# A change to a kernel

A Trainium2 kernel in raw Bass. Each change is traced through the code before it is run; then its result is given, and at the end why.

## The inputs

The reference program's inputs, by name, type and shape:

~~~text
L0_attn_x: float32 [8, 256, 128]
L0_attn_Wq: float32 [1024, 128]
L0_attn_Wk: float32 [1024, 128]
L0_attn_Wv: float32 [2048, 128]
L0_attn_Wb: float32 [16, 128]
L0_attn_Wa: float32 [16, 128]
L0_attn_A_log: float32 [16]
L0_attn_dt_bias: float32 [16]
L0_attn_Wo: float32 [128, 2048]
L0_attn_conv_q: float32 [1024, 4]
L0_attn_conv_k: float32 [1024, 4]
L0_attn_conv_v: float32 [2048, 4]
L0_ffn_weight: float32 [128, 128]
L1_attn_wq: float32 [128, 128]
L1_attn_wk: float32 [32, 128]
L1_attn_wv: float32 [32, 128]
L1_attn_wo: float32 [128, 128]
L1_ffn_Wr: float32 [8, 128]
L1_ffn_Wg: float32 [8, 512, 128]
L1_ffn_Wu: float32 [8, 512, 128]
L1_ffn_Wd: float32 [8, 128, 512]
~~~

## The kernel

This version passes the check below. Parts that the changes do not touch are left out, as marked.

~~~python
import concourse.bass as bass
from concourse import mybir
from contextlib import ExitStack
F32 = mybir.dt.float32
BF16 = mybir.dt.bfloat16
ALU = mybir.AluOpType
ACT = mybir.ActivationFunctionType
AX = mybir.AxisListType
NB, T, D = 8, 256, 128
H, DK, DV = 16, 64, 128
NE, DFF = 8, 512
NP = NB // 2
NT = 16
GH = 2
NG = H // GH
NJ = GH * 4
NN = NP * NG
RK = 10
LAG = 9
# ... lines 20 to 22 left out
def program(nc, x_d, wqkv_d, conv_d, wab_d, gate_d, wo_d, sgn_d, awq_d, awk_d, awv_d, awo_d,
            wr_d, wg_d, wu_d, wd_d, acst_d, ident_d, bmask_d, emask_d, lmask_d, sel_d, reset_d, tri_d, out_d):
    with ExitStack() as ctx:
# ... lines 26 to 29 left out
        bank = [ctx.enter_context(nc.psum_tensor(f"bank{i}", [128, 512], F32)) for i in range(8)]
        X = sb("X", [128, NT, 128])
# ... lines 32 to 77 left out
        xT = sb("xnT", [128, 3, 512])
# ... lines 79 to 85 left out
        sgn = sb("sgn", [128, 128])
# ... lines 87 to 115 left out
        (l_x, l_id, l_wq, l_cv, l_wab, l_gate, l_sel, l_em, l_idp, l_lm, l_rs, l_wo, l_ac, l_sgn) = (
            sem(f"l_{n}") for n in ("x", "id", "wq", "cv", "wab", "gate", "sel", "em", "idp", "lm", "rs", "wo", "ac", "sgn"))
# ... lines 118 to 121 left out
        s_nst, s_nag, s_nvar, s_nrs, s_nxn, s_ntr, s_nxT = (
            sem(f"s_n{n}") for n in ("st", "ag", "var", "rs", "xn", "tr", "xT"))
        s_kproj, s_kcopy, s_ktap, s_kconv, s_ktanh, s_kfin, s_ksq, s_ksel = (
            sem(f"s_k{n}") for n in ("proj", "copy", "tap", "conv", "tanh", "fin", "sq", "sel"))
        s_vproj, s_vcopy, s_vtap, s_vconv, s_vtanh, s_vfin, s_vtr, s_vV = (
            sem(f"s_v{n}") for n in ("proj", "copy", "tap", "conv", "tanh", "fin", "tr", "V"))
        s_gab, s_gd, s_ga, s_gn, s_gl, s_gs = (sem(f"s_g{n}") for n in ("ab", "d", "a", "n", "l", "s"))
        s_ge, s_gk, s_exp, s_am = (sem(f"s_{n}") for n in ("ge", "gk", "exp", "am"))
        s_bi, s_su, s_tt, s_i0, s_iy, s_ix, s_ia, s_ip, s_ib, s_ic, s_in, s_id, s_yfd, s_yfo, s_yfc = (
            sem(f"s_{n}") for n in ("bi", "su", "tt", "i0", "iy", "ix", "ia", "ip", "ib", "ic", "in", "id", "yfd", "yfo", "yfc"))
        s_bo = [sem(f"s_bo{a}") for a in range(4)]
        s_u1p, s_u1, s_v2p, s_v2, s_u2p, s_u2 = (sem(f"s_{n}") for n in ("u1p", "u1", "v2p", "v2", "u2p", "u2"))
        s_o, s_osq, s_ot, s_ms, s_mt, s_r1, s_r2, s_wo, s_x = (
            sem(f"s_{n}") for n in ("o", "osq", "ot", "ms", "mt", "r1", "r2", "wo", "x"))
        s_sgn, s_sgp, s_sgx = sem("s_sgn"), sem("s_sgp"), sem("s_sgx")
# ... lines 137 to 140 left out
        s_de, s_dx, s_dv, s_dr, s_dc, s_et, s_ec, s_eo, s_ex = (
            sem(f"s_{n}") for n in ("de", "dx", "dv", "dr", "dc", "et", "ec", "eo", "ex"))
# ... lines 143 to 150 left out
        def mask(lv, q):
            return lmask[q, lv:lv + 1, :].to_broadcast([q.stop - q.start, NJ, 64])
        def N4(n):
            return AMt[:, n % 3].rearrange("p h b (c n) -> p (h b) c n", c=3)
# ... lines 155 to 162 stand in the diff
                NORMS.append(("ex", j // 2 - 1, 2 * j - 4, 4, xT[:, (j // 2) % 2, :]))
# ... lines 164 to 169 stand in the diff
        NS_SET = 14
        NSU = 29
        NK0 = 2 * LAG
        block = ctx.enter_context(nc.Block())
        @block.sync
        def _(e):
            e.dma_start(X[:, :, :], x_d.rearrange("b (c p) d -> p (b c) d", p=128)).then_inc(l_x, 16)
# ... lines 177 to 188 left out
            e.dma_start(sgn[:, :], sgn_d).then_inc(l_sgn, 16)
            e.wait_ge(s_set, NS_SET)
            def rows(n):
                p, g, sl = n // NG, n % NG, n % 2
# ... lines 193 to 203 left out
            def blocks(n):
# ... lines 205 to 210 left out
                if n:
                    e.wait_ge(s_tt, n)
# ... lines 213 to 222 stand in the diff
            e.dma_start(awv, awv_d).then_inc(l_aw, 16)
            e.dma_start(awo, awo_d).then_inc(l_aw, 16)
# ... lines 225 to 229 left out
            e.wait_ge(s_vproj, 2 * NN)
            e.dma_start(wd, wd_d).then_inc(l_wd, 16)
            for t in range(NT):
                p, k = t // 4, t % 4
                e.wait_ge(s_xe, 4 * (NE * p + NE - 1) + k + 1)
                e.dma_start(out_d[t // 2, (t % 2) * 128:(t % 2) * 128 + 128, :], X[:, t, :]).then_inc(s_out, 16)
            e.wait_ge(s_out, 16 * NT)
        @block.tensor
        def _(e):
            def norm(key, b, free, value):
                i = NI[key]
                _, _, _, w, _ = NORMS[i]
                e.wait_ge(s_nxn, i + 1)
                e.wait_ge(free, value)
                if i:
                    e.wait_ge(s_nxT, i)
# ... lines 246 to 258 stand in the diff
                    e.wait_ge(s_vV, 2 * g - 1 + t % 2)
                ct = ct_of(t)
                e.matmul(bank[0][:, :], wqkv[:, ct * 128:(ct + 1) * 128], xT[:, p % 3, :],
                         start=True, stop=True).then_inc(s_kproj, 1)
            def ksel(t):
                i8, kq, p = (t // 2) % 8, t % 2, t // 16
                rows = bank[7][32 + 32 * kq:48 + 32 * kq, :]
                if p and i8 == 0:
                    e.wait_ge(s_gn, 2 * p)
# ... lines 268 to 277 stand in the diff
                n, hh = v // 2, v % 2
                ct = 16 + v % 16
                if hh:
                    e.wait_ge(s_vtap, v)
                else:
# ... lines 283 to 288 stand in the diff
                n, hh = v // 2, v % 2
                if hh:
                    e.wait_ge(s_vV, v)
                    if n + 1 + LAG < NN:
# ... lines 293 to 300 stand in the diff
                ins.then_inc(s_vtr, 1)
            def spans(i):
                return [(i, 0, 0, 512)] if i < 2 else [(0, 128, 0, 256), (1, 128, 256, 256)]
            def decay(n, i, hh):
# ... lines 305 to 317 left out
            def gram(n, i):
# ... lines 319 to 331 left out
                return N4(n)[64 * q:64 * q + 64, j // 2, j % 2, a:a + 64]
            def fill(k):
# ... lines 334 to 342 stand in the diff
                    for q in range(2):
                        pq = slice(64 * q, 64 * q + 64)
                        ins = e.matmul(bank[4][pq, j * 64:j * 64 + 64], block_of(n, j, q, 64 * q), XP[pq, j, :],
                                       start=True, stop=True)
                ins.then_inc(s_ia, 1)
            def inv_b(n, lv):
                if n and lv == 0:
                    e.wait_ge(s_yfo, n)
                e.wait_ge(s_ip, 2 * n + lv + 1)
# ... lines 352 to 355 left out
                if lv == 1:
# ... lines 357 to 360 left out
            def inv_c(n):
                e.wait_ge(s_id, n + 1)
                for j in range(NJ):
                    ins = e.matmul(bank[4][64:128, j * 64:j * 64 + 64], block_of(n, j, 0, 64), XP[0:64, j, :],
                                   start=True, stop=True)
                ins.then_inc(s_ic, 1)
            def inv_d(n):
                e.wait_ge(s_in, n + 1)
                for j in range(NJ):
                    ins = e.matmul(bank[5][0:64, j * 64:j * 64 + 64], PP[64:128, j, :], YP[64:128, j, :],
                                   start=True, stop=True)
                ins.then_inc(s_yfd, 1)
            def solve1(n):
# ... lines 374 to 376 left out
                e.wait_ge(s_yfo, n + 1)
                e.wait_ge(s_yfc, 2 * n + 2)
                e.wait_ge(s_vV, 2 * n + 2)
# ... lines 380 to 383 left out
            def solve2(n):
                AM = AMt[:, n % 3]
                e.wait_ge(s_u1, n + 1)
                for k in range(2 * GH):
                    ins = e.matmul(bank[6][:, k * 128:(k + 1) * 128], AM[:, k // 2, k % 2, 128:256],
                                   U[:, k // 2, 2 * (k % 2), :], start=True, stop=True)
                ins.then_inc(s_v2p, 1)
            def solve3(n):
                V = Vt[:, n % 4]
                e.wait_ge(s_v2, n + 1)
                for k in range(2 * GH):
                    ins = e.matmul(bank[6][:, k * 128:(k + 1) * 128], YF[:, 2 * k + 1, :], V[:, k // 2, 2 * (k % 2) + 1, :],
                                   start=True, stop=True)
                ins.then_inc(s_u2p, 1)
# ... lines 398 to 410 left out
            def squares(n):
                e.wait_ge(s_ot, 2 * n + 2)
                qv = flat(qb[:, :, :]).rearrange("p (x a i) -> p x a i", a=4, i=32)
                for a in range(4):
                    ins = e.matmul(bank[6][32 * a:32 * a + 32, 0:256].rearrange("p (x i) -> p x i", i=32), ones[:, :], qv[:, :, a, :],
                                   start=True, stop=True)
# ... lines 417 to 425 stand in the diff
                else:
                    e.wait_ge(s_x, 8 * n + 4)
                h = (n % NG) * GH + hh
                for k in range(4):
# ... lines 430 to 435 stand in the diff
            for w in (l_wq, l_sel, l_wab, l_wo):
                e.wait_ge(w, 16)
            for t in range(NK0):
                if t == 10:
                    gates(0)
                kproj(t)
                if t >= 2:
                    ksel(t - 2)
                fill(3)
                if t == 2 * NG - 1:
                    norm(("l0", 1), bank[0], s_ktap, 2 * NG)
            ksel(NK0 - 2)
            ksel(NK0 - 1)
# ... lines 449 to 510 stand in the diff
                x = xT[:, 2, 256 * (j % 2):256 * (j % 2) + 256]
                if i == 0:
                    if j == 0:
                        norm(("at", j), bank[5], s_amk, 1)
                    else:
                        norm(("at", j), bank[5], s_ex, j)
                elif i == 1:
# ... lines 518 to 521 left out
                    e.wait_ge(s_nxT, NI["at", j] + 1)
# ... lines 523 to 528 left out
                elif i < 6:
# ... lines 530 to 614 left out
            def router(p):
                x = xT[:, (p + 1) % 2, :]
                e.wait_ge(s_nxT, NI["ex", p] + 1)
                if p == 0:
                    e.wait_ge(s_sgx, NP)
# ... lines 620 to 624 left out
            def gu(p, ex, jj):
                x = xT[:, (p + 1) % 2, :]
                f = 32 * p + 4 * ex + jj
                if p == 0 and jj == 0 and ex % 2 == 0:
                    e.wait_ge(l_gu[ex], 16)
                    e.wait_ge(l_gu[ex + 1], 16)
                if f >= 2:
                    e.wait_ge(s_rg, f - 1)
                e.matmul(bank[f % 2][:, :], wg[:, ex, jj * 128:(jj + 1) * 128], x, start=True, stop=True).then_inc(s_g, 1)
                if f >= 2:
                    e.wait_ge(s_h, f - 1)
                e.matmul(bank[2 + f % 2][:, :], wu[:, ex, jj * 128:(jj + 1) * 128], x, start=True, stop=True).then_inc(s_u, 1)
# ... lines 637 to 651 left out
            for j in range(10):
                has_a, has_e, p = j < 8, j >= 2, j // 2 - 1
                for i in range(40):
                    if has_e and i == 0 and j % 2 == 0:
                        norm(("ex", p), bank[5], s_ex, j)
# ... lines 657 to 663 left out
                    if 0 <= k < 32:
                        ex = 4 * (j % 2) + k // 8
                        if k % 2 == 0:
                            gu(p, ex, (k % 8) // 2)
                        elif ex:
                            down(p, ex - 1, (k % 8) // 2)
# ... lines 670 to 674 left out
        def _(e):
            def norm(key):
# ... lines 677 to 684 stand in the diff
                    e.wait_ge(s_kfin, t - 1)
                e.activation(ky[:, t % 2, :, 3:259], bank[0][:, :].rearrange("p (b t) -> p b t", b=2), ACT.Copy).then_inc(s_kcopy, 1)
                if t >= NK0:
                    e.wait_ge(s_ksel, t - 1)
                e.activation(kc[:, t % 2, :], bank[0][:, :], ACT.Copy, scale=conv[:, ct_of(t), 3:4]).then_inc(s_ktap, 1)
            def ktanh(t):
                e.wait_ge(s_kconv, 3 * t + 3)
                e.activation(ky[:, t % 2, :, 3:259], kc[:, t % 2, :].rearrange("p (b t) -> p b t", b=2), ACT.Tanh).then_inc(s_ktanh, 1)
# ... lines 693 to 697 left out
            def vcopy(v):
# ... lines 699 to 701 left out
                e.activation(vy[:, v % 2, :, 3:259], bank[0][:, :].rearrange("p (b t) -> p b t", b=2), ACT.Copy).then_inc(s_vcopy, 1)
# ... lines 703 to 706 left out
                e.activation(vc[:, v % 2, :], bank[0][:, :], ACT.Copy, scale=conv[:, 16 + v % 16, 3:4]).then_inc(s_vtap, 1)
            def vtanh(v):
                e.wait_ge(s_vconv, 3 * v + 3)
                e.activation(vy[:, v % 2, :, 3:259], vc[:, v % 2, :].rearrange("p (b t) -> p b t", b=2), ACT.Tanh).then_inc(s_vtanh, 1)
            def vV(v):
                n, hh = v // 2, v % 2
                e.wait_ge(s_vtr, v + 1)
# ... lines 714 to 720 stand in the diff
                e.activation(G[1], G[0], ACT.Abs).then_inc(s_ga, 1)
                e.wait_ge(s_ga, a + 1)
# ... lines 723 to 728 stand in the diff
                e.activation(G[1], G[1], ACT.Ln, bias=cst[32:48, 0:1]).then_inc(s_ga, 1)
# ... lines 730 to 734 left out
            def lengths2(p):
                if p:
                    e.wait_ge(s_rows[0], 144 * 4 * p)
                    e.wait_ge(s_rows[1], 144 * 4 * p)
                for k, r in enumerate((0, 1, 5)):
                    e.wait_ge(s_gs, 10 * p + (2, 4, 4)[k])
                    e.activation(spl[:, 3 * k, :], G[r], ACT.Copy).then_inc(s_gl, 1)
            def lengths3(p):
                for k, r in enumerate((0, 1, 5)):
                    e.wait_ge(s_gs, 10 * p + 5 + k)
                    e.activation(spl[:, 3 * k + 1, :], G[r], ACT.Copy).then_inc(s_gl, 1)
            def exp(n, i):
                q = 6 * n + i
                e.wait_ge(s_ge, q + 1)
                if q >= 2:
                    e.wait_ge(s_am, q - 1)
                e.activation(et[:, q % 2, :], bank[2][:, :], ACT.Exp).then_inc(s_exp, 1)
            def inv_yf(n):
                e.wait_ge(s_iy, 2 * n + 2)
                if n:
                    e.wait_ge(s_u2p, n)
                e.activation(YF[0:64, :, 0:64], YP[0:64], ACT.Copy).then_inc(s_yfc, 1)
                e.activation(YF[64:128, :, 64:128], YP[64:128], ACT.Copy).then_inc(s_yfc, 1)
            def inv_o(n):
# ... lines 759 to 761 left out
                e.activation(YF[0:64, :, 64:128], wide(bank[5])[0:64], ACT.Copy).then_inc(s_yfo, 1)
            def u1(n):
# ... lines 764 to 766 left out
                e.activation(U[:, :, 0:4:2, :], bank[6][:, :].rearrange("p (h b n) -> p h b n", h=GH, b=2), ACT.Copy).then_inc(s_u1, 1)
            def u2(n):
                e.wait_ge(s_u2p, n + 1)
                e.activation(U[:, :, 1:4:2, :], bank[6][:, :].rearrange("p (h b n) -> p h b n", h=GH, b=2), ACT.Copy).then_inc(s_u2, 1)
            def ot(n, hh):
                e.wait_ge(s_o, 2 * n + hh + 1)
                if n:
                    e.wait_ge(s_ms, n)
                e.activation(qb[:, hh, :], bank[6][:, :], ACT.Square).then_inc(s_osq, 1)
# ... lines 776 to 781 stand in the diff
                kcopy(t)
                if t:
# ... lines 784 to 790 stand in the diff
            ksq(NK0 - 1)
            lengths1(0)
            lengths2(0)
            lengths3(0)
            for s in range(LAG, NN + LAG + 3):
# ... lines 796 to 834 stand in the diff
                    e.wait_ge(s_akb, j + 1)
# ... lines 836 to 840 left out
                e.activation(ab[f % 2].bitcast(BF16)[:, 0:512], src, ACT.Copy).then_inc(s_a1, 1)
            def split2(j, i):
                f = 5 * j + i
                e.wait_ge(s_ay, f + 1)
                e.activation(ab[f % 2].bitcast(BF16)[:, 512:1024], yb[f % 2], ACT.Copy).then_inc(s_a2, 1)
# ... lines 846 to 851 left out
            def att(j, i):
                if i == 0:
                    norm(("at", j))
                elif i == 1:
                    split1(j, 0)
                elif i < 6:
# ... lines 858 to 865 left out
                elif i == 38:
                    e.wait_ge(s_et, j + 1)
                    e.activation(CTT, bank[5][:, 0:256], ACT.Copy).then_inc(s_ec, 1)
            def relu(p, ex, jj):
                f = 32 * p + 4 * ex + jj
# ... lines 871 to 874 left out
            for j in range(10):
                has_a, has_e, p = j < 8, j >= 2, j // 2 - 1
                for i in range(40):
                    if has_e and i == 0 and j % 2 == 0:
                        norm(("ex", p))
# ... lines 880 to 890 left out
        def _(e):
            def norm(key):
                i = NI[key]
                _, _, t0, w, _ = NORMS[i]
                s = st[:, i % 2, :]
                st6, mv, rs = (s[:, o:o + k * 4].rearrange("p (k w) -> p k w", k=4) for o, k in ((0, 6), (24, 2), (32, 2)))
                for k in range(w):
                    ins = e.bn_stats(st6[:, k, :], X[:, t0 + k, :])
# ... lines 899 to 904 left out
                e.tensor_scalar(rs[:, 0:w, 0], mv[:, 0:w, 1], 1e-5, None, ALU.add).then_inc(s_nvar, 1)
            def norm2(key):
                i = NI[key]
                _, _, t0, w, _ = NORMS[i]
# ... lines 909 to 913 left out
                for k in range(w):
                    ins = e.tensor_scalar(xn[:, k, :], X[:, t0 + k, :], mv[:, k, 0:1], rs[:, k, 0:1], ALU.subtract, ALU.mult)
                ins.then_inc(s_nxn, 1)
            def conv3(c, y, ct, s_c, v):
                for k in range(3):
                    if k:
                        e.wait_ge(s_c, 3 * v + k)
                    e.scalar_tensor_tensor(c, y[:, :, k:k + 256], conv[:, ct, k:k + 1], c, ALU.mult, ALU.add).then_inc(s_c, 1)
# ... lines 922 to 925 left out
            def kconv(t):
                e.wait_ge(s_kcopy, t + 1)
                e.wait_ge(s_ktap, t + 1)
                conv3(k2(t), ky[:, t % 2], ct_of(t), s_kconv, t)
            def kfin(t):
# ... lines 931 to 934 left out
                e.scalar_tensor_tensor(KQ[:, m % RK, :, t % 2, :], ky[:, t % 2, :, 3:259], 1.0, k2(t), ALU.add, ALU.mult).then_inc(s_kfin, 1)
            def vconv(v):
                e.wait_ge(s_vcopy, v + 1)
                e.wait_ge(s_vtap, v + 1)
                conv3(v2(v), vy[:, v % 2], 16 + v % 16, s_vconv, v)
            def vfin(v):
                e.wait_ge(s_vtanh, v + 1)
                e.scalar_tensor_tensor(v2(v), vy[:, v % 2, :, 3:259], 1.0, v2(v), ALU.add, ALU.mult).then_inc(s_vfin, 1)
            def gates1(p):
                e.wait_ge(s_gab, 2 * p + 2)
                e.tensor_scalar(G[0], bank[0][32:48, :], gate[:, 1:2], None, ALU.add).then_inc(s_gd, 1)
                e.tensor_copy(G[4], bank[0][64:80, :]).then_inc(s_gd, 1)
            def gates2(p):
                a, d = 6 * p, 6 * p
                e.wait_ge(s_ga, 6 * p + 6)
                e.scalar_tensor_tensor(G[1], G[0], 0.0, G[1], ALU.max, ALU.add).then_inc(s_gd, 1)
                e.wait_ge(s_gd, d + 3)
                e.tensor_scalar(G[1], G[1], gate[:, 3:4], None, ALU.mult).then_inc(s_gd, 1)
                e.scalar_tensor_tensor(G[3], G[4], 0.0, G[3], ALU.min, ALU.subtract).then_inc(s_gd, 1)
                e.wait_ge(s_gd, d + 4)
                e.tensor_tensor_scan(G[2], reset, G[1], 0.0, ALU.mult, ALU.add).then_inc(s_gd, 1)
# ... lines 956 to 959 left out
            def lengths2(p):
                d, l = 10 * p, 8 * p
                e.wait_ge(s_gl, l + 1)
                e.scalar_tensor_tensor(G[1], G[4], -0.5, G[2], ALU.mult, ALU.add).then_inc(s_gs, 1)
                e.scalar_tensor_tensor(G[0], G[4], -0.5, G[2], ALU.mult, ALU.subtract).then_inc(s_gs, 1)
                e.wait_ge(s_gs, d + 1)
                e.wait_ge(s_gl, l + 2)
                e.scalar_tensor_tensor(G[5], G[5], -0.5, G[2], ALU.mult, ALU.add).then_inc(s_gs, 1)
                e.scalar_tensor_tensor(G[1], G[3], 0.6931471805599453, G[1], ALU.add, ALU.add).then_inc(s_gs, 1)
# ... lines 969 to 973 left out
            def lengths4(p):
                l = 8 * p
                for k, r in enumerate((0, 1, 5)):
                    e.wait_ge(s_gl, l + 6 + k)
                    e.tensor_tensor(spl[:, 3 * k + 2, :], G[r], spl[:, 3 * k + 1, :], ALU.subtract).then_inc(s_gs, 1)
            def am(n, i):
# ... lines 980 to 992 left out
            def inv_0(n):
# ... lines 994 to 996 left out
                e.wait_ge(s_su, NSU * n + NSU)
# ... lines 998 to 1006 left out
            def inv_p(n, lv):
                e.wait_ge(s_ia, 2 * n + lv + 1)
                e.tensor_tensor(PP[:, :, :], wide(bank[4]), mask(lv, ALL), ALU.mult).then_inc(s_ip, 1)
            def inv_y(n, lv):
                e.wait_ge(s_ib, 2 * n + lv + 1)
                e.tensor_tensor(YP[:, :, :], YP[:, :, :], wide(bank[5]), ALU.subtract).then_inc(s_iy, 1)
                if lv == 0:
                    e.wait_ge(s_iy, 2 * n + 1)
                    e.transpose(XP[:, :, :], YP[:, :, :]).then_inc(s_ix, 1)
                else:
                    e.tensor_tensor(XP[0:64], XP[0:64], wide(bank[4])[0:64], ALU.subtract).then_inc(s_id, 1)
            def inv_n(n):
                e.wait_ge(s_ic, n + 1)
                e.tensor_scalar(PP[64:128], wide(bank[4])[64:128], -1.0, None, ALU.mult).then_inc(s_in, 1)
            def solve2(n):
                V = Vt[:, n % 4]
                e.wait_ge(s_v2p, n + 1)
                e.tensor_tensor(V[:, :, 1:4:2, :], V[:, :, 1:4:2, :], bank[6][:, :].rearrange("p (h b n) -> p h b n", h=GH, b=2),
                                ALU.subtract).then_inc(s_v2, 1)
            def rms(n):
                e.wait_ge(s_ms, n + 1)
                e.transpose(ST[:, :, :], bank[6][:, 0:256].rearrange("p (x i) -> p x i", i=32)).then_inc(s_mt, 1)
                e.wait_ge(s_mt, n + 1)
                if n:
                    e.wait_ge(s_r2, n)
                e.tensor_scalar(RR[:, 0, :, :], ST[:, :, 0].rearrange("p (h t) -> p t h", h=GH), 1.0 / 128, 1e-6,
                                ALU.mult, ALU.add).then_inc(s_r1, 1)
            def wout(n, hh):
                p, f = n // NG, 2 * n + hh
                e.wait_ge(s_wo, f + 1)
                if hh == 0:
                    e.wait_ge(s_r2, n + 1)
                for k in range(4):
                    t = 4 * p + k
                    if f:
# ... lines 1042 to 1047 stand in the diff
            norm(("l0", 0))
            e.memset(ky[:, :, :, 0:3], 0.0).then_inc(s_set, 1)
# ... lines 1050 to 1052 left out
            norm2(("l0", 0))
# ... lines 1054 to 1068 left out
            for t in range(NK0):
                if t == 10:
                    gates1(0)
# ... lines 1072 to 1074 left out
                if t == 9:
                    norm(("l0", 1))
                if t == 11:
                    norm2(("l0", 1))
                if t == 14:
                    gates2(0)
            kfin(NK0 - 1)
            lengths1(0)
            lengths2(0)
            lengths3(0)
            lengths4(0)
            for s in range(LAG, NN + LAG + 3):
                g, i, j, w = s - LAG, s - LAG - 1, s - LAG - 2, s - LAG - 3
# ... lines 1088 to 1137 stand in the diff
            e.wait_ge(s_wz, 1)
# ... lines 1139 to 1145 stand in the diff
            e.tensor_copy(amaskT, bank[5][:, 0:128]).then_inc(s_amk, 1)
            e.wait_ge(l_ac, 16)
            e.wait_ge(s_one, 2)
            def split1(j, i):
# ... lines 1150 to 1153 left out
                e.scalar_tensor_tensor(yb[f % 2], ab[f % 2].bitcast(BF16)[:, 0:512], acst[:, c:c + 1], src, ALU.mult, ALU.add).then_inc(s_ay, 1)
            def split2(j, i):
# ... lines 1156 to 1163 left out
                e.scalar_tensor_tensor(dst, ab[f % 2].bitcast(BF16)[:, 512:1024], acst[:, c + 1:c + 2], yb[f % 2],
                                       ALU.mult, ALU.add).then_inc(s_ad, 1)
# ... lines 1166 to 1191 left out
            def att(j, i):
                if i == 1:
# ... lines 1194 to 1196 left out
                    e.tensor_tensor(kb, bank[6][:, :], acst[:, 4:5].to_broadcast([128, 512]), ALU.add).then_inc(s_akb, 1)
# ... lines 1198 to 1205 left out
                if 6 <= i < 18:
# ... lines 1207 to 1210 left out
                    e.tensor_reduce(MX[:, c, g // 2, m0:m0 + per, g % 2], bank[6 + k % 2][:, :].rearrange("p (m t) -> p m t", m=per),
                                    AX.X, ALU.max).then_inc(s_bx, 1)
# ... lines 1213 to 1274 left out
            def down(p, ex):
# ... lines 1276 to 1278 left out
                for k in range(4):
# ... lines 1280 to 1282 left out
                    e.scalar_tensor_tensor(X[:, t, :], bank[4][:, k * 128:(k + 1) * 128], CB[:, p % 2, k, ex:ex + 1], X[:, t, :],
                                           ALU.mult, ALU.add).then_inc(s_xe, 1)
            for j in range(10):
                has_a, has_e, p = j < 8, j >= 2, j // 2 - 1
                for i in range(40):
# ... lines 1288 to 1291 left out
                    if i == 0 and 0 < j < 8:
                        e.wait_ge(s_sgx, j // 2 + 1)
# ... lines 1294 to 1302 left out
                    if 0 <= k < 32:
                        ex = 4 * (j % 2) + k // 8
# ... lines 1305 to 1311 left out
        def _(e):
            def norm(key):
                i = NI[key]
                _, _, _, w, _ = NORMS[i]
                rs = st[:, i % 2, 32:40].rearrange("p (k w) -> p k w", k=4)
                e.wait_ge(s_nvar, i + 1)
                if i:
                    e.wait_ge(s_nrs, i)
                e.tensor_tensor(rs[:, 0:w, 0], rs[:, 0:w, 0], nh[:, 0:w], ALU.pow).then_inc(s_nrs, 1)
            e.wait_ge(s_set, 2)
            norm(("l0", 0))
            e.wait_ge(s_set, NS_SET)
            def substitute(n):
                c = NSU * n
                e.wait_ge(s_bi, 64 * n + 64)
                if n:
                    e.wait_ge(s_su, c)
                e.memset(diag, -1.0).then_inc(s_su, 1)
                for k in range(14, 0, -1):
                    c += 1
                    e.wait_ge(s_su, c)
                    e.tensor_tensor(tmp[:, :, 0:k, 0:15 - k], sub[:, :, 0:k, k:k + 1].to_broadcast([128, 2, k, 15 - k]),
                                    sub[:, :, k:k + 1, k + 1:16].to_broadcast([128, 2, k, 15 - k]), ALU.mult).then_inc(s_su, 1)
                    c += 1
                    e.wait_ge(s_su, c)
                    e.tensor_tensor(sub[:, :, 0:k, k + 1:16], sub[:, :, 0:k, k + 1:16], tmp[:, :, 0:k, 0:15 - k],
# ... lines 1338 to 1360 stand in the diff
    import concourse.bacc as _bacc
    from concourse import mybir as _mybir
# ... lines 1363 to 1367 left out
    arrays = {
# ... lines 1369 to 1374 left out
        "sgn": i["L0_ffn_weight"].T,
# ... lines 1376 to 1386 left out
    for lv in range(6):
# ... lines 1388 to 1423 left out
~~~

## The check

Each version is built for the chip and then run in the instruction-level simulator with its race detector on. The run must end, and the outputs must be finite and agree with the reference within bounds. A version can fail by a data race, a semaphore race, a deadlock, NaN or inf, wrong values, a read of memory that it has not written, or a refusal by the build. The simulator fills memory that was never written with NaN and refuses most reads of bytes that still belong to an earlier tile.

## Change 1, to the kernel above

~~~diff
--- before.py
+++ after.py
@@ -155,8 +155,8 @@
         def OT(n):
             return Vt[:, n % 4].rearrange("p h t n -> p h (t n)")
         ALL = slice(0, 128)
-        NORMS = [("l0", p, 4 * p, 4, xT[:, p % 3, :]) for p in range(NP)]
-        NORMS += [("sg", p, 4 * p, 4, xT[:, (p + 1) % 3, :]) for p in range(NP)]
+        NORMS = [(a, p, 4 * p, 4, xT[:, p % 3, :]) for a, p in
+                 (("l0", 0), ("l0", 1), ("l0", 2), ("sg", 0), ("l0", 3), ("sg", 1), ("sg", 2), ("sg", 3))]
         NORMS += [("at", 0, 0, 2, xT[:, 2, 0:256]), ("at", 1, 2, 2, xT[:, 2, 256:512])]
         for j in range(2, 10):
             if j % 2 == 0:
@@ -164,6 +164,18 @@
             if j < 8:
                 NORMS.append(("at", j, 2 * j, 2, xT[:, 2, 256 * (j % 2):256 * (j % 2) + 256]))
         NI = {(a, i): k for k, (a, i, _, _, _) in enumerate(NORMS)}
+        GAP = {}
+        for p in range(NP):
+            if p:
+                GAP[NG * p + 2] = ("gates", p)
+            if 1 <= p < NP - 1:
+                GAP[NG * p + 7] = ("norm", ("l0", p + 1))
+            if p < NP - 1:
+                GAP[NG * p + 21] = ("norm", ("sg", p))
+                GAP[NG * p + 22] = ("signed", p)
+        def gap(s, kind):
+            k, v = GAP[s] if s in GAP else (None, None)
+            return v if k == kind else None
         GROUPS = [(g, c) for g in range(4) for c in range(2)]
         BSTEPS = [(0, g, 0) for g in range(4)] + [(1, g, m0) for g in range(4) for m0 in (0, 2)]
         DSTEPS = [(g, c, t) for g in range(4) for c in range(2) for t in range(c + 1)]
@@ -213,10 +225,10 @@
                 for a in range(4):
                     e.wait_ge(s_bo[a], 16 * n + 16)
                     e.dma_start(SU[32 * a:32 * a + 8, 0:1024], scratch[a].rearrange("(m c) r t -> m c (r t)", c=3)[:, 0:2, :]).then_inc(s_bi, 16)
-            for s in range(LAG - 1, NN + LAG + 1):
-                n8, n10 = s - LAG + 1, s - LAG - 1
-                if 0 <= n10 < NN: blocks(n10)
-                if 0 <= n8 < NN: rows(n8)
+            rows(0)
+            for n in range(NN):
+                blocks(n)
+                if n + 1 < NN: rows(n + 1)
             e.wait_ge(s_gk, 3 * NN)
             e.dma_start(awqc, awq_d).then_inc(l_aw, 16)
             e.dma_start(awkc, awk_d).then_inc(l_aw, 16)
@@ -246,13 +258,25 @@
                 for k in range(w):
                     ins = e.transpose(b[:, k * 128:(k + 1) * 128], xn[:, k, :], ident[:, :])
                 ins.then_inc(s_ntr, 1)
+            def gap_wait(s):
+                p = gap(s, "gates")
+                if p is not None:
+                    e.wait_ge(s_gd, 6 * p + 2)
+                key = gap(s, "norm")
+                if key is not None:
+                    e.wait_ge(s_nxT, NI[key] + 1)
+                p = gap(s, "signed")
+                if p is not None:
+                    e.wait_ge(s_sgx, p + 1)
             def kproj(t):
                 m, p = t // 2, t // 16
                 g = m - LAG
                 if t % 16 == 0:
-                    e.wait_ge(s_nxT, p + 1)
-                elif t % 16 == 10:
-                    e.wait_ge(s_gd, 6 * p + 2)
+                    e.wait_ge(s_nxT, NI["l0", p] + 1)
+                elif t == 10:
+                    e.wait_ge(s_gd, 2)
+                if t % 2:
+                    gap_wait(m)
                 if t:
                     e.wait_ge(s_ktap, t)
                 if g > 0:
@@ -268,10 +292,10 @@
                 e.wait_ge(s_ksq, t + 1)
                 e.matmul(rows, sel[:, i8, :], squares_of(t), start=i8 == 0, stop=i8 == 7).then_inc(s_ksel, 1)
             def gates(p):
-                g = NG * p + 4 - LAG
-                e.wait_ge(s_ktap, 16 * p + 10)
-                if g >= 0:
-                    e.wait_ge(s_vtap, 2 * g + 2)
+                if p:
+                    e.wait_ge(s_vV, 2 * (NG * p + 2 - LAG))
+                else:
+                    e.wait_ge(s_ktap, 10)
                 e.matmul(bank[0][32:48, :], wab[:, 0:16], xT[:, p % 3, :], start=True, stop=True).then_inc(s_gab, 1)
                 e.matmul(bank[0][64:80, :], wab[:, 16:32], xT[:, p % 3, :], start=True, stop=True).then_inc(s_gab, 1)
             def vproj(v):
@@ -283,6 +307,8 @@
                     if n:
                         e.wait_ge(s_vV, v)
                     e.wait_ge(s_ktap, min(2 * (n + LAG) + 2, 2 * NN))
+                    if n + LAG >= NN:
+                        gap_wait(n + LAG)
                 e.matmul(bank[0][:, :], wqkv[:, ct * 128:(ct + 1) * 128], xT[:, (n // NG) % 3, :],
                          start=True, stop=True).then_inc(s_vproj, 1)
             def vtr(v):
@@ -293,8 +319,6 @@
                         e.wait_ge(s_ktap, 2 * (n + 1 + LAG) + 1)
                 else:
                     e.wait_ge(s_vtap, v + 2)
-                    if n + LAG < NN and (n + LAG) % NG == 4:
-                        e.wait_ge(s_gd, 6 * ((n + LAG) // NG) + 2)
                 e.wait_ge(s_vfin, v + 1)
                 for k in range(4):
                     ins = e.transpose(bank[0][:, k * 128:(k + 1) * 128], vc[:, hh, k * 128:(k + 1) * 128], ident[:, :])
@@ -334,9 +358,13 @@
                 for _ in range(k):
                     e.matmul(bank[7][96:128, :], identb[:, 0:32], idle[:, :], start=True, stop=True)
             def inv_a(n, lv):
-                if lv == 0 and n:
+                if lv == 0 and n >= 2:
+                    e.wait_ge(s_x, 8 * (n - 1))
+                elif lv == 0 and n:
                     e.wait_ge(s_in, n)
-                if lv == 1 and n >= 2:
+                elif n + 1 < NN:
+                    e.wait_ge(s_ip, 2 * (n + 1) + 1)
+                else:
                     e.wait_ge(s_x, 8 * (n - 1))
                 e.wait_ge(s_ix, 2 * n + lv + 1)
                 for j in range(NJ):
@@ -417,9 +445,7 @@
                 ins.then_inc(s_ms, 1)
             def wout(n, hh):
                 if hh == 0:
-                    if n + 2 < NN:
-                        e.wait_ge(s_ip, 2 * (n + 2) + 1)
-                    elif n + 1 < NN:
+                    if n + 1 < NN:
                         e.wait_ge(s_in, n + 2)
                     else:
                         e.wait_ge(s_x, 8 * n)
@@ -430,6 +456,15 @@
                     ins = e.matmul(bank[4][:, k * 128:(k + 1) * 128], OT(n)[:, hh, k * 128:(k + 1) * 128], wo[:, h, :],
                                    start=True, stop=True)
                 ins.then_inc(s_wo, 1)
+            def signed_mm(p, b, free, value):
+                if p == 0:
+                    e.wait_ge(s_sgn, 1)
+                e.wait_ge(free, value)
+                e.wait_ge(s_nxT, NI["sg", p] + 1)
+                for k in range(4):
+                    ins = e.matmul(b[:, k * 128:(k + 1) * 128], xT[:, p % 3, k * 128:(k + 1) * 128], sgn[:, :],
+                                   start=True, stop=True)
+                ins.then_inc(s_sgp, 1)
             e.wait_ge(l_id, 16)
             norm(("l0", 0), bank[0], l_x, 16)
             e.wait_ge(s_set, NS_SET)
@@ -449,62 +484,46 @@
             for s in range(LAG, NN + LAG + 3):
                 g, i, j, w = s - LAG, s - LAG - 1, s - LAG - 2, s - LAG - 3
                 has_k, has_g, has_i, has_j, has_w = s < NN, 0 <= g < NN, 0 <= i < NN, 0 <= j < NN, w >= 0
+                if has_g: decay(g, 0, 0)
+                if LAG < s <= NN: ksel(2 * s - 2)
+                if LAG < s <= NN: ksel(2 * s - 1)
                 if has_k: kproj(2 * s)
                 else: fill(4)
-                if has_g: decay(g, 0, 0)
-                if has_j: inv_a(j, 1)
-                if 0 < g <= NN: vtr(2 * g - 1)
                 if has_g: decay(g, 0, 1)
                 if has_g: gram(g, 0)
+                if has_j: inv_a(j, 1)
+                if has_g: decay(g, 1, 0)
+                if 0 < g <= NN: vtr(2 * g - 1)
+                if has_w: squares(w)
+                if has_g: gram(g, 1)
+                if has_g: decay(g, 1, 1)
                 if has_j: inv_b(j, 1)
+                if has_g: decay(g, 2, 0)
+                if has_g: gram(g, 2)
+                if has_j: inv_c(j)
+                if gap(s, "gates") is not None: gates(s // NG)
+                if gap(s, "norm") is not None: norm(gap(s, "norm"), bank[0], s_vV, 2 * g)
+                if gap(s, "signed") is not None: signed_mm(gap(s, "signed"), bank[0], s_vV, 2 * g)
+                if has_g: decay(g, 2, 1)
                 if has_k: kproj(2 * s + 1)
                 else: fill(4)
-                if has_g: decay(g, 1, 0)
-                if has_j: inv_c(j)
-                if has_w: squares(w)
-                if has_g: decay(g, 1, 1)
+                if has_j: inv_d(j)
                 if has_g: vproj(2 * g)
-                if has_j: inv_d(j)
-                if has_g: gram(g, 1)
-                if has_g: decay(g, 2, 0)
                 if has_j: solve1(j)
+                if has_w: wout(w, 0)
+                if has_j: solve2(j)
                 if has_g: vproj(2 * g + 1)
                 else: fill(4)
-                if has_j: solve2(j)
-                if has_g: decay(g, 2, 1)
+                if has_w: wout(w, 1)
+                if has_j: solve3(j)
                 if has_i: inv_a(i, 0)
-                if has_w: wout(w, 0)
-                if has_k and s % NG == 4: gates(s // NG)
-                if has_g: gram(g, 2)
-                if has_j: solve3(j)
+                if has_j: out(j, 0)
                 if has_g: vtr(2 * g)
                 if has_i: inv_b(i, 0)
-                if has_j: out(j, 0)
-                if has_w: wout(w, 1)
-                if has_k: ksel(2 * s)
-                if has_k: ksel(2 * s + 1)
                 if not has_k: fill(4)
                 if has_j: out(j, 1)
-                if s % NG == NG - 1 and s + 1 < NN:
-                    norm(("l0", s // NG + 1), bank[0], s_vV, 2 * g + 1)
-            def signed(p):
-                norm(("sg", p), bank[5], s_nxT, NI["sg", p])
-                if p:
-                    signed_mm(p - 1)
-            def signed_mm(p):
-                if p == 0:
-                    e.wait_ge(s_sgn, 1)
-                else:
-                    e.wait_ge(s_sgx, p)
-                e.wait_ge(s_nxT, NI["sg", p] + 1)
-                x = xT[:, (p + 1) % 3, :]
-                for k in range(4):
-                    ins = e.matmul(bank[4][:, k * 128:(k + 1) * 128], x[:, k * 128:(k + 1) * 128], sgn[:, :],
-                                   start=True, stop=True)
-                ins.then_inc(s_sgp, 1)
-            for p in range(NP):
-                signed(p)
-            signed_mm(NP - 1)
+            norm(("sg", NP - 1), bank[5], s_yfo, NN)
+            signed_mm(NP - 1, bank[4], s_x, 8 * NN)
             e.wait_ge(s_nxT, NI["sg", NP - 1] + 1)
             e.transpose(bank[5][:, 0:128], emask[:, 128:256], ident[:, :]).then_inc(s_amt, 1)
             def att(j, i):
@@ -677,8 +696,8 @@
                 i = NI[key]
                 _, _, _, w, home = NORMS[i]
                 e.wait_ge(s_ntr, i + 1)
-                return e.activation(home[:, 0:w * 128], norm_bank[key[0]][:, 0:w * 128], ACT.Copy).then_inc(s_nxT, 1)
-            norm_bank = {"l0": bank[0], "sg": bank[5], "at": bank[5], "ex": bank[5]}
+                b = bank[0] if key[0] == "l0" or key[0] == "sg" and key[1] < NP - 1 else bank[5]
+                return e.activation(home[:, 0:w * 128], b[:, 0:w * 128], ACT.Copy).then_inc(s_nxT, 1)
             def kcopy(t):
                 e.wait_ge(s_kproj, t + 1)
                 if t >= 2:
@@ -714,7 +733,7 @@
                 if n >= 4:
                     e.wait_ge(s_wo, 2 * (n - 4) + 2)
                 e.activation(Vt[:, n % 4, hh, :, :], bank[0][:, :].rearrange("p (t n) -> p t n", t=4), ACT.Copy).then_inc(s_vV, 1)
-            def gates(p):
+            def gates1(p):
                 a = 6 * p
                 e.wait_ge(s_gd, 6 * p + 2)
                 e.activation(G[3], G[4], ACT.Abs).then_inc(s_ga, 1)
@@ -723,6 +742,8 @@
                 e.activation(G[3], G[3], ACT.Exp, scale=-1.0).then_inc(s_ga, 1)
                 e.wait_ge(s_ga, a + 2)
                 e.activation(G[1], G[1], ACT.Exp, scale=-1.0).then_inc(s_ga, 1)
+            def gates2(p):
+                a = 6 * p
                 e.wait_ge(s_ga, a + 3)
                 e.activation(G[3], G[3], ACT.Ln, bias=cst[32:48, 0:1]).then_inc(s_ga, 1)
                 e.wait_ge(s_ga, a + 4)
@@ -776,6 +797,8 @@
                 e.activation(OT(n)[:, hh, :], bank[6][:, :], ACT.Copy).then_inc(s_ot, 1)
             e.wait_ge(l_gate, 16)
             e.activation(gate[:, 2:3], gate[:, 0:1], ACT.Exp).then_inc(s_gexp, 1)
+            e.wait_ge(l_sgn, 16)
+            e.activation(sgn[:, :], sgn[:, :], ACT.Sign).then_inc(s_sgn, 1)
             norm(("l0", 0))
             e.wait_ge(s_set, NS_SET)
             for t in range(NK0):
@@ -784,7 +807,8 @@
                     ktanh(t - 1)
                     ksq(t - 1)
                 if t == 11:
-                    gates(0)
+                    gates1(0)
+                    gates2(0)
                 if t == 2 * NG - 1:
                     norm(("l0", 1))
             ktanh(NK0 - 1)
@@ -796,39 +820,37 @@
                 g, i, j, w = s - LAG, s - LAG - 1, s - LAG - 2, s - LAG - 3
                 has_k, has_g, has_i, has_j, has_w = s < NN, 0 <= g < NN, 0 <= i < NN, 0 <= j < NN, w >= 0
                 has_l, p = s % NG == 0 and 0 < s <= NN, s // NG - 1
-                if has_k: kcopy(2 * s)
                 if has_g: exp(g, 0)
                 if has_l: lengths1(p)
+                if has_g: exp(g, 1)
+                if has_k: kcopy(2 * s)
+                if 0 < g <= NN: vtanh(2 * g - 1)
+                if has_g: exp(g, 2)
+                if has_g: exp(g, 3)
                 if 0 < g <= NN: vV(2 * g - 1)
-                if has_g: exp(g, 1)
+                if has_l: lengths2(p)
+                if has_g: exp(g, 4)
+                if has_j: inv_yf(j)
+                if gap(s, "norm") is not None: norm(gap(s, "norm"))
+                if gap(s, "gates") is not None: gates1(s // NG)
+                if has_g: exp(g, 5)
                 if has_k: kcopy(2 * s + 1)
-                if has_g: exp(g, 2)
-                if has_l: lengths2(p)
-                if has_j: inv_yf(j)
-                if has_k: ktanh(2 * s)
-                if has_g: exp(g, 3)
-                if has_g: vcopy(2 * g)
                 if has_j: inv_o(j)
                 if has_l: lengths3(p)
-                if has_k: ktanh(2 * s + 1)
-                if has_g: exp(g, 4)
+                if has_g: vcopy(2 * g)
+                if has_k: ktanh(2 * s)
                 if has_j: u1(j)
                 if has_g: vcopy(2 * g + 1)
                 if has_k: ksq(2 * s)
+                if has_j: u2(j)
+                if has_k: ktanh(2 * s + 1)
                 if has_g: vtanh(2 * g)
-                if has_g: exp(g, 5)
+                if has_j: ot(j, 0)
+                if has_g: vV(2 * g)
                 if has_k: ksq(2 * s + 1)
-                if has_j: u2(j)
-                if has_g: vV(2 * g)
-                if has_j: ot(j, 0)
-                if has_g: vtanh(2 * g + 1)
                 if has_j: ot(j, 1)
-                if has_k and s % NG == 4: gates(s // NG)
-                if s % NG == NG - 1 and s + 1 < NN: norm(("l0", s // NG + 1))
-            e.wait_ge(l_sgn, 16)
-            e.activation(sgn[:, :], sgn[:, :], ACT.Sign).then_inc(s_sgn, 1)
-            for p in range(NP):
-                norm(("sg", p))
+                if gap(s, "gates") is not None: gates2(s // NG)
+            norm(("sg", NP - 1))
             def split1(j, i):
                 f = 5 * j + i
                 if i == 0:
@@ -1042,6 +1064,10 @@
                         e.wait_ge(s_x, 4 * (f - 1) + k + 1)
                     e.scalar_tensor_tensor(X[:, t, :], bank[4][:, k * 128:(k + 1) * 128], RR[:, 1, k, hh:hh + 1], X[:, t, :],
                                            ALU.mult, ALU.add).then_inc(s_x, 1)
+            def signed(p, b):
+                e.wait_ge(s_sgp, p + 1)
+                e.tensor_tensor(X[:, 4 * p:4 * p + 4, :], X[:, 4 * p:4 * p + 4, :], b[:, :].rearrange("p (t n) -> p t n", t=4),
+                                ALU.add).then_inc(s_sgx, 1)
             e.memset(cst[:, 0:1], 1.0).then_inc(s_set, 1)
             e.memset(nh[:, :], -0.5).then_inc(s_set, 1)
             e.wait_ge(l_x, 16)
@@ -1088,50 +1114,43 @@
                 has_k, has_g, has_i, has_j, has_w = s < NN, 0 <= g < NN, 0 <= i < NN, 0 <= j < NN, w >= 0
                 has_l, p = s % NG == 0 and 0 < s <= NN, s // NG - 1
                 has_n = s % NG == NG - 1 and s + 1 < NN
+                if 0 < g <= NN: vconv(2 * g - 1)
                 if has_l: lengths1(p)
+                if has_g: am(g, 0)
+                if has_g: am(g, 1)
                 if 0 < g <= NN: vfin(2 * g - 1)
                 if has_j: inv_p(j, 1)
+                if has_g: am(g, 2)
+                if has_w: rms(w)
+                if has_g: am(g, 3)
+                if has_l: lengths2(p)
+                if has_j: inv_y(j, 1)
+                if gap(s, "norm") is not None: norm2(gap(s, "norm"))
+                if has_g: am(g, 4)
+                if has_j: inv_n(j)
+                if gap(s, "gates") is not None: gates1(s // NG)
+                if gap(s, "signed") is not None: signed(gap(s, "signed"), bank[0])
+                if has_g: am(g, 5)
                 if has_k: kconv(2 * s)
-                if has_l: lengths2(p)
-                if has_g: am(g, 0)
-                if has_g: am(g, 1)
-                if has_j: inv_y(j, 1)
                 if has_l: lengths3(p)
+                if gap(s + 1, "norm") is not None: norm(gap(s + 1, "norm"))
+                if has_i: inv_0(i)
+                if has_w: wout(w, 0)
                 if has_k: kfin(2 * s)
-                if has_j: inv_n(j)
+                if has_j: solve2(j)
+                if has_l: lengths4(p)
                 if has_k: kconv(2 * s + 1)
-                if has_l: lengths4(p)
-                if has_w: rms(w)
-                if has_g: am(g, 2)
-                if has_g: am(g, 3)
+                if has_w: wout(w, 1)
+                if has_i: inv_p(i, 0)
                 if has_g: vconv(2 * g)
-                if has_i: inv_0(i)
-                if has_n: norm(("l0", s // NG + 1))
                 if has_k: kfin(2 * s + 1)
-                if has_j: solve2(j)
                 if has_g: vfin(2 * g)
-                if has_i: inv_p(i, 0)
-                if has_g: am(g, 4)
-                if has_g: am(g, 5)
-                if has_n: norm2(("l0", s // NG + 1))
-                if has_k and s % NG == 4: gates1(s // NG)
-                if has_g: vconv(2 * g + 1)
-                if has_w: wout(w, 0)
                 if has_i: inv_y(i, 0)
-                if has_w: wout(w, 1)
-                if has_k and s % NG == 4: gates2(s // NG)
-            def signed(p):
-                e.wait_ge(s_sgp, p + 1)
-                e.tensor_tensor(X[:, 4 * p:4 * p + 4, :], X[:, 4 * p:4 * p + 4, :], bank[4][:, :].rearrange("p (t n) -> p t n", t=4),
-                                ALU.add).then_inc(s_sgx, 1)
-            e.wait_ge(s_x, 8 * NN)
-            for p in range(NP):
-                norm(("sg", p))
-                norm2(("sg", p))
-                if p:
-                    signed(p - 1)
+                if gap(s - 1, "gates") is not None: gates2(s // NG)
+            norm(("sg", NP - 1))
+            norm2(("sg", NP - 1))
             e.memset(W2[:, 512:1792], 0.0).then_inc(s_wz, 1)
-            signed(NP - 1)
+            signed(NP - 1, bank[4])
             e.memset(flat(U[:, :, :, :]), 0.0).then_inc(s_one, 1)
             e.memset(YFf[:, 256:328], 1.0).then_inc(s_one, 1)
             e.wait_ge(l_aw, 96)
@@ -1139,7 +1158,6 @@
             for dst, src, x in ((awq, awqc, 16), (awk, awkc, 4)):
                 e.tensor_copy(dst.rearrange("p x (g c) -> p (x g) c", g=2)[:, :, 0:48].rearrange("p x (r d) -> p x r d", r=6),
                               src.rearrange("p (x d) -> p x d", x=x).unsqueeze(2).to_broadcast([128, x, 6, 8])).then_inc(s_awm, 1)
-            e.wait_ge(s_sgx, 1)
             norm(("at", 0))
             norm2(("at", 0))
             e.wait_ge(s_amt, 1)
@@ -1338,23 +1356,17 @@
                                     ALU.subtract).then_inc(s_su, 1)
             norm(("l0", 1))
             for s in range(LAG, NN + LAG + 3):
-                i, w = s - LAG - 1, s - LAG - 3
-                if 0 <= i < NN: substitute(i)
+                g, w = s - LAG, s - LAG - 3
                 if w >= 0:
                     e.wait_ge(s_r1, w + 1)
                     if w:
                         e.wait_ge(s_x, 8 * w)
                     e.tensor_tensor(RR[:, 1, :, :], RR[:, 0, :, :], nh[:, :].rearrange("p (t h) -> p t h", t=4), ALU.pow).then_inc(s_r2, 1)
-                if s % NG == NG - 1 and s + 1 < NN:
-                    if i >= 0:
-                        e.wait_ge(s_su, NSU * (i + 1))
-                    if w >= 0:
-                        e.wait_ge(s_r2, w + 1)
-                    norm(("l0", s // NG + 1))
+                if gap(s + 1, "norm") is not None:
+                    norm(gap(s + 1, "norm"))
+                if g < NN: substitute(g)
             e.wait_ge(s_r2, NN)
-            for p in range(NP):
-                norm(("sg", p))
-            for key in [k[:2] for k in NORMS[2 * NP:]]:
+            for key in [k[:2] for k in NORMS[2 * NP - 1:]]:
                 norm(key)
 def kernel(**inputs):
     import numpy as np
~~~

### Trace

1. The diff in order.
 - NORMS is reordered: l0 0-2, sg0, l0 3, sg1-3. The sg home becomes `xT[:, p % 3, :]`.
 - GAP is new: gates at s=10, 18, 26; l0 norms at 15, 23; sg norms at 21, 29, 37; signed at 22, 30, 38.
 - sync: the `rows`/`blocks` loop is rewritten.
 - tensor: new `gap_wait`; changed waits in `kproj`, `gates`, `vproj`, `vtr`, `inv_a`, `wout`; `signed_mm` takes a bank; loop reordered, `ksel` one step later.
 - scalar: norm bank choice, gates split, Sign moved to the front, loop reordered.
 - vector: `signed(p, b)`, loop reordered, tail loses `wait_ge(s_x, 8 * NN)` and `wait_ge(s_sgx, 1)`.
 - gpsimd: `substitute(g)` moves to the end of a step, norms go by GAP, and the tail list starts at `2 * NP - 1`.

2. NORMS against call order. s runs 9..43, NN=32. Calls come as l0 0 and l0 1 (prologue), 15: l0 2, 21: sg0, 23: l0 3, 29: sg1, 37: sg2, tail: sg3, at 0. That is NORMS index 0..8. The gpsimd tail begins at index 7, which is sg3. Counts match.

3. Is an xT slot overwritten early? sg0 writes slot 0 at s=21; its last l0 reader is `vproj` n=7 at s=16. `signed` reads it at 22, l0 3 rewrites it at 23, and `kproj(48)` at s=24 reads it after `s_nxT >= NI["l0", 3] + 1` = 5. sg1 takes slot 1 at 29 (last `vproj` n=15, s=24), and sg2 slot 2 at 37 (n=23, s=32). Closed.

4. Is bank 0 free for the gap work? At s=15, g=6, `norm` waits `s_vV` 12, so vV(11) is done. vtr(11) itself waited `s_ktap` 2*(5+1+9)+1 = 31, so kproj(30) has been consumed. Afterwards `kproj(31)` takes `gap_wait(15)`, `s_nxT` 3. For signed at 22, kproj(45) waits `s_sgx` 1. At s=38 there is no kproj; `vproj(58)` has n=29, n+9=38, and waits `s_sgx` 3 there. Closed on all three users.

5. Can the new order deadlock? Step s=10, g=1.
 - PE issues decay(0,0), ksel, kproj(20), ..., vtr(1), ..., gates(1) with `s_vV` 2. vV(1) comes on ACT after exp 3, and decay(1,1) precedes gates on PE. vtr(1) needs vfin(1), early on DVE, and ktap 21, early on ACT.
 - kproj(21) waits `s_gd` 8; DVE `gates1` stands before am(g,5) and needs only `s_gab`. ACT `gates1` stands before exp 5. No cycle shows.
 - Middle trip s=20, j=9: inv_a(9,1) waits `s_ip` 21, produced by inv_p(10,0) at s=19. inv_b(9,1) needs inv_p(9,1), after am 0 and 1, whose gram(g,0) precedes inv_a on PE. inv_c needs inv_y(9,1); rms ahead of it needs squares, already issued. wout(8,0) waits `s_in` 10, given by inv_n(9) earlier in the step.

6. gpsimd: RR(w) needs rms(w) of the same step; the `substitute(g-1)` before it needs blocks(g-1), fed by the previous step's am, with `s_tt` g-1 from inv_0(g-2). DVE's inv_0(g-1) waits `s_su` from that substitute, later in step s. Sync issues blocks(n), then rows(n+1), in production order. Lines 193-210 are left out, so their own waits are not judged; nothing printed closes a loop.

7. Bank 4. wout(w,1) is read by DVE, then inv_a(i,0) with i=w+2 overwrites it after `s_x >= 8 * (n - 1)` = 8(w+1): exactly wout(w) complete. For i=1 the wait is `s_in` 1, after inv_n(0) has read bank 4. wout's own first write waits `s_in` n+2. At n=31 it waits `s_x` 248. Closed.

8. X for sg0..sg2: does DVE's `bn_stats` see the wout results under a semaphore? sg0's DVE `norm` is called at s=20 (`gap(s + 1)`). The last writer of X[:, 0:4] is wout(7,1) at s=19, `s_x` 64. PE's inv_a(9,0) at s=19 waits `s_x` 8*8 = 64, then increments `s_ia`, and DVE's inv_p(9,0) at s=19 waits `s_ia` 19, after wout(7,1) in the list. So DVE has waited, through PE, on those writes before it reads. sg1 (inv_a(17,0)) and sg2 (inv_a(25,0)) are alike. Closed by a chain, not by a direct wait.

9. The same question for sg3. wout(31) runs at s=43, where i=33 and j=32, so no inv_a, inv_p or am remains. DVE's last instructions are wout(31,1), f=63, k=0..3: `scalar_tensor_tensor(X[:, t, :], ...)` for t=12..15, raising `s_x` to 253..256. Their waits are `s_x >= 4 * (f - 1) + k + 1` = 249..252, the hh=0 writes only. `gap(42, "gates")` is None. Next comes `norm(("sg", NP - 1))`, whose lines run unbroken from `i = NI[key]` to `e.bn_stats(st6[:, k, :], X[:, t0 + k, :])` with t0=12: no wait before the read. The removed tail held `e.wait_ge(s_x, 8 * NN)` = 256 at that point, and nothing replaces it; PE's `s_x` 256 wait in `signed_mm(3)` comes later than this norm.

10. Does queue order cover it? The Trainium skill's VectorE page says the DRAIN between Vector instructions does not make a same-engine read-after-write safe; a semaphore is wanted, and an unguarded read saw stale data on trn2. (One intervening instruction removed that staleness in the measurement, but X[:, 15] is last written only three reads before its own read, and issue order is not completion.) The kernel itself waits on `s_x` inside wout and on `s_c` in conv3 for such same-engine reads. The reads of X[:, 12..15] are therefore unordered with the four writes on every schedule.

11. The other removed wait, `s_sgx` 1 before norm at 0: it reads X[:, 0:2], written by signed(0) at s=22. PE's kproj(45) waited `s_sgx` 1, and DVE later waits on PE products such as `s_kproj` through `s_kcopy`. Closed. signed(3) itself follows `s_sgp` 4, which follows PE's `s_x` 256, so its read-modify-write is ordered.

12. Weighing: the reordered loop shows no cycle, and bank and slot reuse are covered. The one open access is sg3's `bn_stats` on X after wout(31,1), the removed `s_x` wait. Values would probably still come out right in an in-order simulation, so the race detector is what should report it: a data race in X on the Vector engine.

Verdict before the run: it fails with a data race (chance of passing: 14 in 100).

### Result

The version deadlocked.

~~~text
DeadlockException: Deadlock detected!
simulate(): machine quiescent with 12 timeline(s) still parked — deadlock:
  Core 0: DVE waits for PE, PE waits for DVE.
  Core 0: DVE is stuck at I-14217 (TensorTensor, kernel.py:1031): s_ia (Sem168) is 0 and must be >= 1. PE I-1224 (Matmult, kernel.py:373) would add 1, but comes 16 instructions after I-1208, where PE is stuck; 63 more instructions would add to it.
  Core 0: PE is stuck at I-1208 (EventSemaphore, just before kernel.py:373): s_ip (Sem169) is 0 and must be >= 3. DVE I-14217 (TensorTensor, kernel.py:1031) would add 1, but DVE is stuck at it; 63 more instructions would add to it.
  Core 0: PL is stuck at I-19443 (EventSemaphore, just before kernel.py:1347): s_bi (Sem162) is 128 and must be >= 192. SP I-134 (DMACopy, kernel.py:227) would add 16, but comes 6 instructions after I-127, where SP is stuck;
~~~

## Trying a fix

PE is stuck in `inv_a` on `s_ip` 3, which is `2 * (n + 1) + 1` at n=0. `inv_a(0, 0)` matches neither new `lv == 0` branch and falls into `elif n + 1 < NN`. DVE stands in `inv_p(0, 0)` on `s_ia` 1, which `inv_a(0, 0)` would raise. The PL line is cut. The same branch also fails at lv=1: `inv_a(j, 1)` precedes `inv_a(j + 1, 0)`, so `inv_p(j + 1, 0)` cannot come first. A repair needs only bank 4 free: `inv_b(n, 0)` already made PE wait for `inv_p(n, 0)`, and `inv_a(n, 0)` for `wout(n - 2)`. Both last branches go. Hidden behind this, step 9 shows a separate lost order: `s_x` before sg3's `bn_stats`; its wait returns.

~~~diff
--- before.py
+++ after.py
@@ -363,8 +363,4 @@
                 elif lv == 0 and n:
                     e.wait_ge(s_in, n)
-                elif n + 1 < NN:
-                    e.wait_ge(s_ip, 2 * (n + 1) + 1)
-                else:
-                    e.wait_ge(s_x, 8 * (n - 1))
                 e.wait_ge(s_ix, 2 * n + lv + 1)
                 for j in range(NJ):
@@ -1148,4 +1144,5 @@
                 if has_i: inv_y(i, 0)
                 if gap(s - 1, "gates") is not None: gates2(s // NG)
+            e.wait_ge(s_x, 8 * NN)
             norm(("sg", NP - 1))
             norm2(("sg", NP - 1))
~~~

With the impossible `s_ip` wait gone, `inv_a(0, 0)` can start, and every later `inv_a` follows readers that PE has already waited for. The restored `s_x` 256 is raised by DVE instructions issued before the wait, so it adds no cycle. The reordered loop has not yet run past its first inverse; a bank or buffer reuse resting on left-out waits could still surface, which is the main risk. The printed order shows no other cycle. Chance of passing: 70 in 100.

The patched version passed the check.

The run confirms that the loop ends and that bank 4 needs no wait of its own at lv=1; the patched version was not run on a chip. The patch cures the deadlock. It takes back only the two last branches that the change gave `inv_a` and the removal of the `s_x` wait from the tail of the Vector engine's list. The restored `e.wait_ge(s_x, 8 * NN)` was never tested alone, so the run does not prove that its absence would have been reported. The printed lines show no other place to mend; reuse that rests on left-out lines is vouched for by the run alone.

## Why change 1 failed

The deciding rule comes from the code: a wait must not need an increment that lies behind itself. In the kernel before the change, separate `if` lines gave (0, 0) no wait, and the `s_ip` wait stood in `wout`, after `inv_a(i, 0)`. A chip would hang as well, since the two engines wait on each other's semaphores.

The trace in hindsight. Step 5 is where it went wrong. It says "inv_a(9,1) waits `s_ip` 21, produced by inv_p(10,0) at s=19". Since i = s - 10, `inv_p(10, 0)` stands at s=20, after `inv_p(9, 1)`, the 20th increment, which needs `s_ia` 20 from `inv_a(9, 1)`. Recounting i there shows the cycle.

The same step's s=10 walk stopped at `kproj(21)`, before `inv_a(0, 0)`, the call that hung. Step 7 evaluated i=1 and i=w+2 but not the branch that n=0 takes. Step 12's "the reordered loop shows no cycle" rests on these.

Steps 9 and 10 named a second fault, the missing `s_x` wait before the `bn_stats` of sg3. The failing run stopped before it, and no version without that wait was run past the deadlock. No wait orders those reads behind the writes, as step 10 says. The Trainium skill's VectorE page saw staleness vanish with one intervening instruction, and three stand between each write and its read here, so whether a chip would read stale data is open. The patched version does not have this fault, because it waits for `s_x` 256 before that norm.

To carry over. When separate `if` waits are merged into one `elif` chain, evaluate every (n, lv) pair, n=0 included. For each awaited count, name the increment that reaches it and check that this increment, and the instructions ahead of it on its engine, need neither the waiting instruction nor anything behind it on its own engine.
